# Splitting the first load of x, and reordering the vector engine's masking, query stores and weight split at the start of each layer, with matching waits on the tensor engine

A Trainium2 kernel in raw Bass, reviewed for correctness before it was run.

## The reference

~~~python
import numpy as np
import jax
import jax.numpy as jnp
def _softmax(x, axis=-1):
    return jax.nn.softmax(x, axis=axis)
def _gelu(x):
    return jax.nn.gelu(x, approximate=True)
def _silu(x):
    return jax.nn.silu(x)
def _sigmoid(x):
    return jax.nn.sigmoid(x)
def _layernorm(x, axis=-1, eps=1e-05):
    m = jnp.mean(x, axis=axis, keepdims=True)
    v = jnp.var(x, axis=axis, keepdims=True)
    return (x - m) / jnp.sqrt(v + eps)
def _scatter_add(tgt, idx, src, axis=0):
    return tgt.at[idx].add(src)
def _segment_sum(src, seg, n):
    return jax.ops.segment_sum(src, seg, n)
kernel_name = 'mk_adj_resnorm_d1_adj_r2_e16536'
def setup_inputs(seed: int=0):
    np.random.seed(seed)
    _w = jnp.asarray
    def _rec_inputs():
        import jax
        import jax.numpy as jnp
        _gk = jax.random.key(seed)
        x = -0.0002928 + 1 * jax.random.normal(jax.random.fold_in(_gk, 1), (2048, 256), jnp.float32)
        _a = jax.random.bernoulli(jax.random.fold_in(_gk, 2), 0.00390625, (2048, 2048))
        _a = jnp.logical_or(_a, jnp.swapaxes(_a, -1, -2))
        _a = jnp.logical_or(_a, jnp.eye(2048, dtype=bool))
        _af = _a.astype(jnp.float32)
        adj = _af
        return (x, adj)
    x, adj = _rec_inputs()
    def _L0_gnn_setup():
        import jax, jax.numpy as jnp
        import numpy as np
        N = 4096
        D = 256
        L = 2
        NEG_SLOPE = 0.01
        def _gat_layer(x, W, adj):
            proj = x @ W
            Wh, Ws = jnp.split(proj, 2, axis=-1)
            scores = Wh @ Ws.T
            a = jax.nn.softmax(scores, axis=-1) * adj
            out = a @ Wh
            out = out + x
            return jax.nn.leaky_relu(out, NEG_SLOPE)
        key = jax.random.key(seed)
        k1, k2, k3 = jax.random.split(key, 3)
        inputs = jax.random.normal(k1, (N, D), dtype=jnp.float32)
        adj = jax.random.randint(k2, (N, N), 0, 2).astype(jnp.float32)
        W_stack = jax.random.normal(k3, (L, D, 2 * D), dtype=jnp.float32) * (1.0 / np.sqrt(D))
        return {'inputs': inputs, 'adj': adj, 'W_stack': W_stack}
    _L0_gnn_all = _L0_gnn_setup()
    _L0_gnn_in = {k: v for k, v in _L0_gnn_all.items() if k in ('W_stack',)}
    del _L0_gnn_all
    return {'x': x, 'adj': adj, 'L0_gnn_W_stack': _L0_gnn_in['W_stack']}
def reference(x, adj, L0_gnn_W_stack):
    import jax
    import jax.numpy as jnp
    def _L0_gnn_ref(inputs, adj, W_stack):
        import jax, jax.numpy as jnp
        import numpy as np
        N = 4096
        D = 256
        L = 2
        NEG_SLOPE = 0.01
        def _gat_layer(x, W, adj):
            proj = x @ W
            Wh, Ws = jnp.split(proj, 2, axis=-1)
            scores = Wh @ Ws.T
            a = jax.nn.softmax(scores, axis=-1) * adj
            out = a @ Wh
            out = out + x
            return jax.nn.leaky_relu(out, NEG_SLOPE)
        x = inputs
        for l in range(W_stack.shape[0]):
            x = _gat_layer(x, W_stack[l], adj)
        return x
    x = _layernorm(x + _L0_gnn_ref(x, adj, L0_gnn_W_stack), axis=-1)
    return x
_drawn_inputs = setup_inputs
def setup_inputs(seed=0):
    import zlib
    import numpy as np
    out = dict(_drawn_inputs(seed))
    spreads = {}
    factors = {}
    for name, (base, spread) in spreads.items():
        noise = np.random.default_rng([zlib.crc32(name.encode()), seed]).standard_normal(out[name].shape)
        drawn = base * np.exp(spread * noise) if base else spread * noise
        out[name] = jnp.asarray(drawn.astype(out[name].dtype))
    for name, factor in factors.items():
        out[name] = (out[name] * factor).astype(out[name].dtype)
    return out
~~~

## The kernel before

This version passed the check below.

~~~python
from contextlib import ExitStack
import concourse.bass as bass
from concourse import mybir
F32 = mybir.dt.float32
F32R = mybir.dt.float32r
ALU = mybir.AluOpType
ACT = mybir.ActivationFunctionType
AX_X = mybir.AxisListType.X
P = 128
BANK = 512
NEG_SLOPE = 0.01
EPS = 1e-05
def gat_resnorm_kernel(nc: bass.Bass, x: bass.AP, adj: bass.AP, W: bass.AP, out: bass.AP):
    N, D = x.shape
    L = W.shape[0]
    T = N // P
    K = D // P
    C = N // BANK
    Q = C
    JB = BANK // P
    TPG = T // C
    X_PARTS = [(0, 2), (2, 5), (5, T)]
    TP_BANKS = 3
    BANK_OF_GROUP = [q % TP_BANKS for q in range(Q)]
    XB = 4
    assert L == 2 and K == 2 and C == 4 and T % 2 == 0 and T >= 8 and 2 * D == BANK
    x_dram = x.rearrange("(t p) d -> p t d", p=P)
    adj_dram = adj.rearrange("(t p) n -> t p n", p=P)
    out_dram = out.rearrange("(t p) d -> t p d", p=P)
    w_dram = W.rearrange("l (k p) c -> l p k c", p=P)
    with ExitStack() as ctx:
        def sb(name, shape, dt=F32):
            return ctx.enter_context(nc.sbuf_tensor(name, shape, dt))
        def sem(name):
            return ctx.enter_context(nc.semaphore(name))
        scores = ctx.enter_context(nc.psum_tensor("scores", [P, C, BANK], F32))
        tp = ctx.enter_context(nc.psum_tensor("tp", [P, TP_BANKS, BANK], F32))
        pv = ctx.enter_context(nc.psum_tensor("pv", [P, BANK], F32))
        ident = sb("ident", [P, P])
        w_raw = sb("w_raw", [P, L, K, 2 * D])
        wa_hi = sb("wa_hi", [P, L, K, D], F32R)
        wa_lo = sb("wa_lo", [P, L, K, D], F32R)
        m_hi = sb("m_hi", [P, L, K, D], F32R)
        m_lo = sb("m_lo", [P, L, K, D], F32R)
        x_all = sb("x_all", [P, L, T, D])
        x_stage = sb("x_stage", [P, 2, D])
        keys_hi = sb("keys_hi", [P, K, N], F32R)
        keys_lo = sb("keys_lo", [P, K, N], F32R)
        wh = sb("wh", [P, T, 2 * D], F32R)
        yT = sb("yT", [P, T, K, P])
        yT_hi = sb("yT_hi", [P, 2, K, P], F32R)
        yT_lo = sb("yT_lo", [P, 2, K, P], F32R)
        adj_sb = sb("adj_sb", [P, 2, N])
        probs = sb("probs", [P, 2, N])
        probsT_hi = sb("probsT_hi", [P, Q, BANK], F32R)
        probsT_lo = sb("probsT_lo", [P, Q, BANK], F32R)
        bank_max = sb("bank_max", [P, 2, C])
        neg_max = sb("neg_max", [P, 2])
        bank_sum = sb("bank_sum", [P, 2, C])
        row_sum = sb("row_sum", [P, 2])
        inv_sum = sb("inv_sum", [P, 2])
        pv_lo = sb("pv_lo", [P, 2, D])
        pv_res = sb("pv_res", [P, 2, D])
        pv_sum = sb("pv_sum", [P, 2, D])
        x_last = sb("x_last", [P, 2, D])
        resid = sb("resid", [P, 2, D])
        stats = sb("stats", [P, 2, nc.vector.BN_STATS_DIM])
        mean_var = sb("mean_var", [P, 2, 2])
        var_eps = sb("var_eps", [P, 2])
        inv_std = sb("inv_std", [P, 2])
        minus_half = sb("minus_half", [P, 1])
        eps = sb("eps", [P, 1])
        normed = sb("normed", [P, 2, D])
        w_loaded = [sem(f"w_loaded{l}") for l in range(L)]
        x_loaded = [sem(f"x_loaded{i}") for i in range(len(X_PARTS))]
        adj_loaded = [sem("adj_loaded0"), sem("adj_loaded1")]
        out_stored = [sem("out_stored0"), sem("out_stored1")]
        consts_ready = sem("consts_ready")
        wa_hi_ready = sem("wa_hi_ready")
        wa_split = sem("wa_split")
        wT_ready = sem("wT_ready")
        wT_hi_ready = sem("wT_hi_ready")
        wT_split = sem("wT_split")
        m_ready = sem("m_ready")
        m_hi_ready = sem("m_hi_ready")
        m_split = sem("m_split")
        x_staged = sem("x_staged")
        xT_ready = sem("xT_ready")
        xT_hi_ready = sem("xT_hi_ready")
        xT_split = sem("xT_split")
        keys_hi_ready = sem("keys_hi_ready")
        keys_lo_ready = sem("keys_lo_ready")
        wh_ready = sem("wh_ready")
        wh_hi_ready = sem("wh_hi_ready")
        wh_split = sem("wh_split")
        y_ready = sem("y_ready")
        y_stored = sem("y_stored")
        yT_hi_ready = sem("yT_hi_ready")
        yT_split = sem("yT_split")
        scores_ready = sem("scores_ready")
        bank_max_ready = sem("bank_max_ready")
        neg_max_ready = sem("neg_max_ready")
        probs_ready = sem("probs_ready")
        row_sum_ready = sem("row_sum_ready")
        inv_sum_ready = sem("inv_sum_ready")
        masked = sem("masked")
        probsT_ready = sem("probsT_ready")
        probsT_hi_ready = sem("probsT_hi_ready")
        probsT_split = sem("probsT_split")
        pv_ready = sem("pv_ready")
        pv_lo_ready = sem("pv_lo_ready")
        pv_res_ready = sem("pv_res_ready")
        pv_sum_ready = sem("pv_sum_ready")
        x_next_ready = sem("x_next_ready")
        resid_ready = sem("resid_ready")
        stats_ready = sem("stats_ready")
        mean_var_ready = sem("mean_var_ready")
        var_eps_ready = sem("var_eps_ready")
        inv_std_ready = sem("inv_std_ready")
        last_sums = sem("last_sums")
        normed_ready = sem("normed_ready")
        xT_hi, xT_lo = (a[:, 0:Q // 2, :].rearrange("p q (t k i) -> p (q t) k i", k=K, i=P)
                        for a in (probsT_hi, probsT_lo))
        def wT(h):
            return (a[:, Q // 2 + h, :].rearrange("p (m k) -> p m k", m=K) for a in (probsT_hi, probsT_lo))
        wT_bank = [[scores[:, 0, :], scores[:, 1, :]], [tp[:, 2, :], pv[:, :]]]
        m_bank = [scores[:, 0, :], tp[:, 0, :]]
        y_bank = [[tp[:, 0, :], tp[:, 1, :]], [tp[:, 2, :], pv[:, :]]]
        wh_bank = [scores[:, 2, 0:D], scores[:, 3, 0:D]]
        def pv_bank(t):
            return scores[:, 0, :] if isinstance(t, int) and t == T - 1 else pv[:, :]
        def by_k(bank):
            return bank.rearrange("p (k i) -> p k i", k=K)
        block = ctx.enter_context(nc.Block())
        @block.sync
        def _(sp):
            def load_adj(t, b):
                sp.dma_start(adj_sb[:, b, :], adj_dram[t]).then_inc(adj_loaded[b], 16)
            def store_out(t, b):
                sp.wait_ge(normed_ready, t + 1)
                sp.dma_start(out_dram[t], normed[:, b, :]).then_inc(out_stored[b], 16)
            def load_x(i):
                part = slice(*X_PARTS[i])
                sp.dma_start(x_all[:, 0, part, :], x_dram[:, part, :]).then_inc(x_loaded[i], 16)
            def load_w(l):
                sp.dma_start(w_raw[:, l, :, :], w_dram[l]).then_inc(w_loaded[l], 16)
            load_x(0)
            load_w(0)
            load_x(1)
            load_x(2)
            for l in range(1, L):
                load_w(l)
            load_adj(0, 0)
            load_adj(1, 1)
            with sp.Fori(1, T // 2) as u:
                for b in range(2):
                    sp.wait_ge(masked, C * (2 * u + b - 1))
                    load_adj(2 * u + b, b)
            for b in range(2):
                sp.wait_ge(masked, C * (T + b - 1))
                load_adj(b, b)
            for b in range(2):
                sp.wait_ge(masked, C * (T + b + 1))
                load_adj(2 + b, b)
            with sp.Fori(2, T // 2) as u:
                for b in range(2):
                    sp.wait_ge(masked, C * (T + 2 * u + b - 1))
                    load_adj(2 * u + b, b)
                    store_out(2 * u + b - 4, b)
            for t in range(T - 4, T):
                store_out(t, t % 2)
            for b in range(2):
                sp.wait_ge(out_stored[b], 16 * (T // 2))
        @block.gpsimd
        def _(pool):
            nc.gpsimd.memset(ident[:], 0.0).then_inc(consts_ready, 1)
            pool.wait_ge(consts_ready, 1)
            nc.gpsimd.affine_select(out=ident[:], in_=ident[:], compare_op=ALU.not_equal, fill=1.0,
                                    base=0, pattern=[[-1, P]], channel_multiplier=1).then_inc(consts_ready, 1)
            nc.gpsimd.memset(minus_half[:], -0.5).then_inc(consts_ready, 1)
            nc.gpsimd.memset(eps[:], EPS).then_inc(consts_ready, 1)
            pool.wait_ge(consts_ready, 4)
            def copy_keys_lo(l, t, i):
                g = l * T + t
                pool.wait_ge(xT_split, g + 1)
                nc.gpsimd.tensor_copy(keys_lo[:, :, bass.ts(t, P)], xT_lo[:, i, :, :].bitcast(F32)
                                      ).then_inc(keys_lo_ready, 1)
            def add_x(l, t, b):
                g = l * T + t
                pool.wait_ge(pv_lo_ready, g + 1)
                nc.gpsimd.tensor_tensor(pv_res[:, b, :], pv_lo[:, b, :], x_all[:, l, t, :],
                                        ALU.add).then_inc(pv_res_ready, 1)
            def add_resid(t, b, reuse):
                pool.wait_ge(x_next_ready, T * (L - 1) + t + 1)
                if reuse:
                    pool.wait_ge(normed_ready, t - 1)
                nc.gpsimd.tensor_tensor(resid[:, b, :], x_last[:, b, :], x_all[:, 0, t, :],
                                        ALU.add).then_inc(resid_ready, 1)
            def inverse_std(t, b):
                pool.wait_ge(mean_var_ready, t + 1)
                nc.gpsimd.tensor_tensor(var_eps[:, b:b + 1], mean_var[:, b, 1:2], eps[:],
                                        ALU.add).then_inc(var_eps_ready, 1)
                pool.wait_ge(var_eps_ready, t + 1)
                nc.gpsimd.tensor_tensor(inv_std[:, b:b + 1], var_eps[:, b:b + 1], minus_half[:],
                                        ALU.pow).then_inc(inv_std_ready, 1)
            for l in range(L):
                last = l == L - 1
                if l == 0:
                    copy_keys_lo(l, 0, 0)
                for t in range(1, XB):
                    copy_keys_lo(l, t, t)
                with pool.Fori(1, T // XB) as u:
                    for i in range(XB):
                        copy_keys_lo(l, XB * u + i, i)
                if not last:
                    with pool.Fori(0, T // 2 - 1) as u:
                        for b in range(2):
                            add_x(l, 2 * u + b, b)
                    add_x(l, T - 2, 0)
                    copy_keys_lo(l + 1, 0, 0)
                    add_x(l, T - 1, 1)
                else:
                    for t in range(4):
                        add_x(l, t, t % 2)
                        if t:
                            inverse_std(t - 1, 1 - t % 2)
                        add_resid(t, t % 2, t >= 2)
                    with pool.Fori(2, T // 2 - 1) as u:
                        for b in range(2):
                            add_x(l, 2 * u + b, b)
                            inverse_std(2 * u + b - 1, 1 - b)
                            add_resid(2 * u + b, b, True)
                    add_x(l, T - 2, 0)
                    inverse_std(T - 3, 1)
                    add_resid(T - 2, 0, True)
                    inverse_std(T - 2, 0)
                    inverse_std(T - 1, 1)
        @block.scalar
        def _(act):
            def wT_round(l, h):
                act.wait_ge(wT_ready, 2 * l + h + 1)
                hi, _ = wT(h)
                nc.scalar.copy(hi, by_k(wT_bank[l][h])).then_inc(wT_hi_ready, 1)
            def m_round(l):
                act.wait_ge(m_ready, l + 1)
                nc.scalar.copy(m_hi[:, l, :, :], by_k(m_bank[l])).then_inc(m_hi_ready, 1)
            def xT_round(l, t, i, reuse):
                g = l * T + t
                act.wait_ge(xT_ready, g + 1)
                if reuse:
                    act.wait_ge(keys_hi_ready, g - XB + 1)
                    act.wait_ge(wh_ready, g - XB + 1)
                nc.scalar.copy(xT_hi[:, i, :, :], by_k(tp[:, i % 2, 0:D])).then_inc(xT_hi_ready, 1)
            def copy_keys_hi(l, t, i):
                act.wait_ge(xT_hi_ready, l * T + t + 1)
                nc.scalar.copy(keys_hi[:, :, bass.ts(t, P)], xT_hi[:, i, :, :].bitcast(F32)
                               ).then_inc(keys_hi_ready, 1)
            def wh_round(l, t, b):
                act.wait_ge(wh_ready, l * T + t + 1)
                nc.scalar.copy(wh[:, t, 0:D], wh_bank[b]).then_inc(wh_hi_ready, 1)
            def scale_pv_lo(l, t, b):
                g = l * T + t
                act.wait_ge(pv_ready, g + 1)
                act.wait_ge(inv_sum_ready, g + 1)
                nc.scalar.activation(pv_lo[:, b, :], pv_bank(t)[:, D:2 * D], ACT.Copy,
                                     scale=inv_sum[:, b:b + 1]).then_inc(pv_lo_ready, 1)
            def probsT_round(l, t, q):
                act.wait_ge(probsT_ready, Q * (l * T + t) + q + 1)
                nc.scalar.copy(probsT_hi[:, q, :], tp[:, BANK_OF_GROUP[q], :]).then_inc(probsT_hi_ready, 1)
            def exponentials(l, t, b):
                g = l * T + t
                act.wait_ge(neg_max_ready, g + 1)
                for c in range(C):
                    nc.scalar.activation(probs[:, b, c * BANK:(c + 1) * BANK], scores[:, c, :], ACT.Exp,
                                         bias=neg_max[:, b:b + 1], accum_out=bank_sum[:, b, c:c + 1]
                                         ).then_inc(probs_ready, 1)
            def first_rounds(l):
                xT_round(l, 0, 0, l > 0)
                xT_round(l, 1, 1, l > 0)
            def keys_step(l, t, i):
                xT_round(l, t + 2, (i + 2) % XB, l > 0 or not (isinstance(t, int) and t + 2 < XB))
                copy_keys_hi(l, t + 1, (i + 1) % XB)
                wh_round(l, t, i % 2)
            first_rounds(0)
            wT_round(0, 0)
            wT_round(0, 1)
            for l in range(L):
                copy_keys_hi(l, 0, 0)
                for t in range(XB):
                    keys_step(l, t, t)
                if l == 0:
                    m_round(0)
                with act.Fori(1, T // XB - 1) as u:
                    for i in range(XB):
                        keys_step(l, XB * u + i, i)
                keys_step(l, T - 4, 0)
                keys_step(l, T - 3, 1)
                copy_keys_hi(l, T - 1, XB - 1)
                wh_round(l, T - 2, 0)
                wh_round(l, T - 1, 1)
                if l == 0:
                    wT_round(1, 0)
                    wT_round(1, 1)
                exponentials(l, 0, 0)
                if l == 0:
                    m_round(1)
                for q in range(Q):
                    probsT_round(l, 0, q)
                exponentials(l, 1, 1)
                with act.Fori(1, T // 2) as u:
                    for b in range(2):
                        s = 2 * u + b
                        scale_pv_lo(l, s - 2, b)
                        for q in range(Q):
                            probsT_round(l, s - 1, q)
                        exponentials(l, s, b)
                probsT_round(l, T - 1, 0)
                probsT_round(l, T - 1, 1)
                scale_pv_lo(l, T - 2, 0)
                probsT_round(l, T - 1, 2)
                probsT_round(l, T - 1, 3)
                if l < L - 1:
                    first_rounds(l + 1)
                scale_pv_lo(l, T - 1, 1)
        @block.vector
        def _(dve):
            def split_wa(l):
                dve.wait_ge(w_loaded[l], 16)
                nc.vector.tensor_copy(wa_hi[:, l, :, :], w_raw[:, l, :, 0:D]).then_inc(wa_hi_ready, 1)
                dve.wait_ge(wa_hi_ready, l + 1)
                nc.vector.tensor_tensor(wa_lo[:, l, :, :], w_raw[:, l, :, 0:D], wa_hi[:, l, :, :].bitcast(F32),
                                        ALU.subtract).then_inc(wa_split, 1)
            def wT_rest(l, h):
                dve.wait_ge(wT_hi_ready, 2 * l + h + 1)
                hi, lo = wT(h)
                nc.vector.tensor_tensor(lo, by_k(wT_bank[l][h]), hi.bitcast(F32),
                                        ALU.subtract).then_inc(wT_split, 1)
            def m_rest(l):
                dve.wait_ge(m_hi_ready, l + 1)
                nc.vector.tensor_tensor(m_lo[:, l, :, :], by_k(m_bank[l]), m_hi[:, l, :, :].bitcast(F32),
                                        ALU.subtract).then_inc(m_split, 1)
            def stage_x(l, t, b, reuse):
                if reuse:
                    dve.wait_ge(xT_ready, l * T + t - 1)
                if l > 0:
                    dve.wait_ge(x_next_ready, (l - 1) * T + t + 1)
                nc.vector.tensor_copy(x_stage[:, b, :], x_all[:, l, t, :]).then_inc(x_staged, 1)
            def xT_rest(l, t, i, reuse):
                g = l * T + t
                if reuse:
                    dve.wait_ge(keys_lo_ready, g - XB + 1)
                dve.wait_ge(xT_hi_ready, g + 1)
                nc.vector.tensor_tensor(xT_lo[:, i, :, :], by_k(tp[:, i % 2, 0:D]),
                                        xT_hi[:, i, :, :].bitcast(F32), ALU.subtract).then_inc(xT_split, 1)
            def wh_rest(l, t, b):
                dve.wait_ge(wh_hi_ready, l * T + t + 1)
                nc.vector.tensor_tensor(wh[:, t, D:2 * D], wh_bank[b], wh[:, t, 0:D].bitcast(F32),
                                        ALU.subtract).then_inc(wh_split, 1)
            def store_y(l, n):
                for k in range(K):
                    dve.wait_ge(y_ready, K * (l * C + n) + k + 1)
                    nc.vector.tensor_copy(yT[:, n * TPG:(n + 1) * TPG, k, :],
                                          y_bank[n % 2][k].rearrange("p (t i) -> p t i", t=TPG)
                                          ).then_inc(y_stored, 1)
            def split_y(l, t, b, reuse):
                g = l * T + t
                if reuse:
                    dve.wait_ge(scores_ready, C * (g - 1))
                if isinstance(t, int) and t == 0:
                    dve.wait_ge(y_stored, K * (l * C + 1))
                if isinstance(t, int) and t == TPG:
                    dve.wait_ge(y_stored, K * (l + 1) * C)
                nc.vector.tensor_copy(yT_hi[:, b, :, :], yT[:, t, :, :]).then_inc(yT_hi_ready, 1)
                dve.wait_ge(yT_hi_ready, g + 1)
                nc.vector.tensor_tensor(yT_lo[:, b, :, :], yT[:, t, :, :], yT_hi[:, b, :, :].bitcast(F32),
                                        ALU.subtract).then_inc(yT_split, 1)
            def maximum(l, t, b, c):
                dve.wait_ge(scores_ready, C * (l * T + t) + c + 1)
                nc.vector.tensor_reduce(bank_max[:, b, c:c + 1], scores[:, c, :], AX_X,
                                        ALU.max).then_inc(bank_max_ready, 1)
            def negate_max(l, t, b):
                dve.wait_ge(bank_max_ready, C * (l * T + t + 1))
                nc.vector.tensor_reduce(neg_max[:, b:b + 1], bank_max[:, b, :], AX_X, ALU.max,
                                        negate=True).then_inc(neg_max_ready, 1)
            def mask(l, t, b):
                g = l * T + t
                dve.wait_ge(adj_loaded[b], 8 * (g - b) + 16)
                for c in range(C):
                    cols = slice(c * BANK, (c + 1) * BANK)
                    dve.wait_ge(probs_ready, C * g + c + 1)
                    nc.vector.tensor_tensor(probs[:, b, cols], probs[:, b, cols], adj_sb[:, b, cols],
                                            ALU.mult).then_inc(masked, 1)
                nc.vector.tensor_reduce(row_sum[:, b:b + 1], bank_sum[:, b, :], AX_X,
                                        ALU.add).then_inc(row_sum_ready, 1)
                dve.wait_ge(row_sum_ready, g + 1)
                nc.vector.reciprocal(inv_sum[:, b:b + 1], row_sum[:, b:b + 1]).then_inc(inv_sum_ready, 1)
            def probsT_rest(l, t, q):
                dve.wait_ge(probsT_hi_ready, Q * (l * T + t) + q + 1)
                nc.vector.tensor_tensor(probsT_lo[:, q, :], tp[:, BANK_OF_GROUP[q], :],
                                        probsT_hi[:, q, :].bitcast(F32), ALU.subtract
                                        ).then_inc(probsT_split, 1)
            def add_values(l, t, b):
                dve.wait_ge(pv_res_ready, l * T + t + 1)
                nc.vector.scalar_tensor_tensor(out=pv_sum[:, b, :], in0=pv_bank(t)[:, 0:D],
                                               scalar=inv_sum[:, b:b + 1], in1=pv_res[:, b, :],
                                               op0=ALU.mult, op1=ALU.add).then_inc(pv_sum_ready, 1)
            def leaky_relu(l, t, b, reuse):
                g = l * T + t
                dve.wait_ge(pv_sum_ready, g + 1)
                if l < L - 1:
                    dst = x_all[:, l + 1, t, :]
                else:
                    dst = x_last[:, b, :]
                    if reuse:
                        dve.wait_ge(resid_ready, t - 1)
                nc.vector.scalar_tensor_tensor(out=dst, in0=pv_sum[:, b, :], scalar=NEG_SLOPE,
                                               in1=pv_sum[:, b, :], op0=ALU.mult, op1=ALU.max
                                               ).then_inc(x_next_ready, 1)
            def statistics(t, b):
                dve.wait_ge(resid_ready, t + 1)
                nc.vector.bn_stats(stats[:, b, :], resid[:, b, :]).then_inc(stats_ready, 1)
            def aggregate(b):
                nc.vector.bn_aggr(mean_var[:, b, :], stats[:, b, :]).then_inc(mean_var_ready, 1)
            def normalise(t, b, reuse):
                if reuse:
                    dve.wait_ge(out_stored[b], 8 * (t - b))
                dve.wait_ge(inv_std_ready, t + 1)
                nc.vector.tensor_scalar(normed[:, b, :], resid[:, b, :], mean_var[:, b, 0:1],
                                        inv_std[:, b:b + 1], ALU.subtract, ALU.mult).then_inc(normed_ready, 1)
            def step(l, s, b, scoring=True, finish=True, split=True):
                first = isinstance(s, int)
                mask(l, s - 1, 1 - b)
                if split:
                    split_y(l, s + 1, 1 - b, True)
                if not scoring:
                    probsT_rest(l, s - 1, 0)
                    probsT_rest(l, s - 1, 1)
                    probsT_rest(l, s - 1, 2)
                    probsT_rest(l, s - 1, 3)
                if finish:
                    add_values(l, s - 2, b)
                    leaky_relu(l, s - 2, b, not (first and s < 4))
                if scoring:
                    for c in range(C - 1):
                        maximum(l, s, b, c)
                    probsT_rest(l, s - 1, 0)
                    probsT_rest(l, s - 1, 1)
                    maximum(l, s, b, C - 1)
                    negate_max(l, s, b)
                if l == L - 1 and not (first and s < 3):
                    normalise(s - 3, 1 - b, not (first and s < 5))
                if l == L - 1 and finish:
                    statistics(s - 2, b)
                    dve.wait_ge(stats_ready, s - 1)
                    if scoring:
                        probsT_rest(l, s - 1, 2)
                    aggregate(b)
                elif scoring:
                    probsT_rest(l, s - 1, 2)
                if scoring:
                    probsT_rest(l, s - 1, 3)
            def last_epilogue(l, b):
                t, g = T - 1, (l + 1) * T - 1
                dve.wait_ge(pv_lo_ready, g + 1)
                nc.vector.scalar_tensor_tensor(out=pv_res[:, b, :], in0=pv_bank(t)[:, 0:D],
                                               scalar=inv_sum[:, b:b + 1], in1=pv_lo[:, b, :],
                                               op0=ALU.mult, op1=ALU.add).then_inc(last_sums, 1)
                dve.wait_ge(last_sums, 1)
                nc.vector.tensor_tensor(pv_sum[:, b, :], pv_res[:, b, :], x_all[:, l, t, :],
                                        ALU.add).then_inc(last_sums, 1)
                dve.wait_ge(last_sums, 2)
                nc.vector.scalar_tensor_tensor(out=x_last[:, b, :], in0=pv_sum[:, b, :], scalar=NEG_SLOPE,
                                               in1=pv_sum[:, b, :], op0=ALU.mult, op1=ALU.max
                                               ).then_inc(last_sums, 1)
                dve.wait_ge(last_sums, 3)
                nc.vector.tensor_tensor(resid[:, b, :], x_last[:, b, :], x_all[:, 0, t, :],
                                        ALU.add).then_inc(last_sums, 1)
                dve.wait_ge(last_sums, 4)
                nc.vector.bn_stats(stats[:, b, :], resid[:, b, :]).then_inc(stats_ready, 1)
            def keys_step(l, t, i, stage=True):
                if stage:
                    stage_x(l, t + 3, (i + 1) % 2, True)
                if not (isinstance(t, int) and t == 0):
                    wh_rest(l, t - 1, (i + 1) % 2)
                xT_rest(l, t + 2, (i + 2) % XB, l > 0 or not (isinstance(t, int) and t + 2 < XB))
            for l in range(L):
                if l == 0:
                    dve.wait_ge(x_loaded[0], 16)
                    stage_x(l, 0, 0, False)
                    stage_x(l, 1, 1, False)
                    split_wa(l)
                    xT_rest(l, 0, 0, False)
                    xT_rest(l, 1, 1, False)
                    dve.wait_ge(x_loaded[1], 16)
                    stage_x(l, 2, 0, True)
                    wT_rest(l, 0)
                    wT_rest(l, 1)
                for t in range(XB):
                    if l == 0 and t + 3 == X_PARTS[2][0]:
                        dve.wait_ge(x_loaded[2], 16)
                    keys_step(l, t, t)
                    if l > 0 and t == 1:
                        add_values(l - 1, T - 1, 1)
                    if l > 0 and t == 2:
                        leaky_relu(l - 1, T - 1, 1, True)
                if l == 0:
                    m_rest(0)
                with dve.Fori(1, T // XB - 1) as u:
                    for i in range(XB):
                        keys_step(l, XB * u + i, i)
                keys_step(l, T - 4, 0)
                keys_step(l, T - 3, 1, stage=False)
                for t in range(T - 3, T):
                    wh_rest(l, t, t % 2)
                if l == 0:
                    wT_rest(1, 0)
                    wT_rest(1, 1)
                store_y(l, 0)
                split_y(l, 0, 0, l > 0)
                split_y(l, 1, 1, l > 0)
                for c in range(C):
                    maximum(l, 0, 0, c)
                negate_max(l, 0, 0)
                for n in range(1, C):
                    store_y(l, n)
                if l == 0:
                    m_rest(1)
                    split_wa(1)
                step(l, 1, 1, finish=False)
                for t in range(2, 6):
                    step(l, t, t % 2)
                with dve.Fori(3, T // 2 - 1) as u:
                    for b in range(2):
                        step(l, 2 * u + b, b)
                step(l, T - 2, 0)
                step(l, T - 1, 1, split=False)
                step(l, T, 0, scoring=False, split=False)
                if l < L - 1:
                    stage_x(l + 1, 0, 0, True)
                    stage_x(l + 1, 1, 1, True)
                    xT_rest(l + 1, 0, 0, True)
                    xT_rest(l + 1, 1, 1, True)
                    stage_x(l + 1, 2, 0, True)
                else:
                    normalise(T - 2, 0, True)
                    last_epilogue(l, 1)
                    dve.wait_ge(stats_ready, T)
                    aggregate(1)
                    normalise(T - 1, 1, True)
        @block.tensor
        def _(pe):
            def transpose_x(l, t, b, reuse):
                g = l * T + t
                pe.wait_ge(x_staged, g + 1)
                if reuse:
                    pe.wait_ge(xT_split, g - 1)
                for k in range(K):
                    mm = nc.tensor.transpose(tp[:, b, k * P:(k + 1) * P], x_stage[:, b, k * P:(k + 1) * P],
                                             ident[:])
                mm.then_inc(xT_ready, 1)
            def transpose_w(l):
                pe.wait_ge(w_loaded[l], 16)
                for h in range(2):
                    for m in range(K):
                        for k in range(K):
                            mm = nc.tensor.transpose(wT_bank[l][h][:, m * D + k * P:m * D + (k + 1) * P],
                                                     w_raw[:, l, k, h * D + m * P:h * D + (m + 1) * P], ident[:])
                    mm.then_inc(wT_ready, 1)
            def make_m(l):
                pe.wait_ge(wT_split, 2 * l + 2)
                (a_hi, a_lo), (b_hi, b_lo) = wT(0), wT(1)
                for k in range(K):
                    rows, dst = slice(k * P, (k + 1) * P), m_bank[l][:, k * D:(k + 1) * D]
                    for m in range(K):
                        nc.tensor.matmul(dst, a_hi[:, m, rows], b_hi[:, m, :], start=(m == 0), stop=False)
                        nc.tensor.matmul(dst, a_hi[:, m, rows], b_lo[:, m, :], start=False, stop=False)
                        mm = nc.tensor.matmul(dst, a_lo[:, m, rows], b_hi[:, m, :], start=False,
                                              stop=(m == K - 1))
                mm.then_inc(m_ready, 1)
            def project(l, t, i, reuse):
                g, b = l * T + t, i % 2
                pe.wait_ge(xT_split, g + 1)
                if reuse:
                    pe.wait_ge(wh_split, g - 1)
                for k in range(K):
                    nc.tensor.matmul(wh_bank[b], xT_hi[:, i, k, :], wa_hi[:, l, k, :], start=(k == 0), stop=False)
                    nc.tensor.matmul(wh_bank[b], xT_hi[:, i, k, :], wa_lo[:, l, k, :], start=False, stop=False)
                    mm = nc.tensor.matmul(wh_bank[b], xT_lo[:, i, k, :], wa_hi[:, l, k, :],
                                          start=False, stop=(k == K - 1))
                mm.then_inc(wh_ready, 1)
            def queries(l, n):
                pe.wait_ge(keys_hi_ready, l * T + (n + 1) * TPG)
                pe.wait_ge(keys_lo_ready, l * T + (n + 1) * TPG)
                if n >= 2:
                    pe.wait_ge(y_stored, K * (l * C + n - 1))
                cols = slice(n * BANK, (n + 1) * BANK)
                for f in range(K):
                    dst, rows = y_bank[n % 2][f], slice(f * P, (f + 1) * P)
                    for k in range(K):
                        nc.tensor.matmul(dst, m_hi[:, l, k, rows], keys_hi[:, k, cols], start=(k == 0), stop=False)
                        nc.tensor.matmul(dst, m_hi[:, l, k, rows], keys_lo[:, k, cols], start=False, stop=False)
                        mm = nc.tensor.matmul(dst, m_lo[:, l, k, rows], keys_hi[:, k, cols],
                                              start=False, stop=(k == K - 1))
                    mm.then_inc(y_ready, 1)
            def score(l, t, b, c):
                for k in range(K):
                    cols = slice(c * BANK, (c + 1) * BANK)
                    nc.tensor.matmul(scores[:, c, :], yT_hi[:, b, k, :], keys_hi[:, k, cols],
                                     start=(k == 0), stop=False)
                    nc.tensor.matmul(scores[:, c, :], yT_hi[:, b, k, :], keys_lo[:, k, cols],
                                     start=False, stop=False)
                    mm = nc.tensor.matmul(scores[:, c, :], yT_lo[:, b, k, :], keys_hi[:, k, cols],
                                          start=False, stop=(k == K - 1))
                mm.then_inc(scores_ready, 1)
            def transpose_probs(l, t, b, q):
                g = l * T + t
                pe.wait_ge(masked, C * g + q + 1)
                bank = BANK_OF_GROUP[q]
                if q >= TP_BANKS:
                    pe.wait_ge(probsT_split, Q * g + q - TP_BANKS + 1)
                elif not (isinstance(t, int) and g == 0):
                    held = max(r for r in range(Q) if BANK_OF_GROUP[r] == bank)
                    pe.wait_ge(probsT_split, Q * (g - 1) + held + 1)
                for j in range(JB):
                    lhs = probs[:, b, (q * JB + j) * P:(q * JB + j + 1) * P]
                    mm = nc.tensor.transpose(tp[:, bank, j * P:(j + 1) * P], lhs, ident[:])
                mm.then_inc(probsT_ready, 1)
            def weigh(l, t, q):
                g = l * T + t
                pe.wait_ge(probsT_split, Q * g + q + 1)
                bank = pv_bank(t)
                if q == 0 and not (isinstance(t, int) and t in (0, T - 1)):
                    pe.wait_ge(pv_sum_ready, g)
                for j in range(JB):
                    first, final = q == 0 and j == 0, q == Q - 1 and j == JB - 1
                    rows = q * JB + j
                    hi, lo = (a[:, q, j * P:(j + 1) * P] for a in (probsT_hi, probsT_lo))
                    def with_lo():
                        nc.tensor.matmul(bank[:, 0:D], lo, wh[:, rows, 0:D], start=False, stop=False)
                    if final:
                        with_lo()
                    mm = nc.tensor.matmul(bank, hi, wh[:, rows, :], start=first, stop=final)
                    if not final:
                        with_lo()
                if q == Q - 1:
                    mm.then_inc(pv_ready, 1)
            def step(l, s, b):
                g = l * T + s
                pe.wait_ge(yT_split, g + 1)
                for c in range(C):
                    if c == C - 1:
                        transpose_probs(l, s - 1, 1 - b, 0)
                        transpose_probs(l, s - 1, 1 - b, 1)
                    pe.wait_ge(probs_ready, C * (g - 1) + c + 1)
                    score(l, s, b, c)
                value_rest(l, s - 1, 1 - b, s)
            def value_rest(l, t, b, s):
                transpose_probs(l, t, b, 2)
                weigh(l, t, 0)
                transpose_probs(l, t, b, 3)
                weigh(l, t, 1)
                weigh(l, t, 2)
                if isinstance(s, int) and s == T - 1:
                    transpose_probs(l, T - 1, 1, 0)
                    transpose_probs(l, T - 1, 1, 1)
                if isinstance(s, int) and s == T and l < L - 1:
                    transpose_x(l + 1, 0, 0, True)
                    transpose_x(l + 1, 1, 1, True)
                weigh(l, t, 3)
            def keys_step(l, t, i):
                transpose_x(l, t + 2, i % 2, True)
                project(l, t, i, l > 0 or not (isinstance(t, int) and t < 2))
            pe.wait_ge(consts_ready, 2)
            transpose_x(0, 0, 0, False)
            transpose_x(0, 1, 1, False)
            transpose_w(0)
            pe.wait_ge(wa_split, 1)
            for l in range(L):
                for t in range(XB):
                    keys_step(l, t, t)
                if l == 0:
                    make_m(0)
                with pe.Fori(1, T // XB - 1) as u:
                    for i in range(XB):
                        keys_step(l, XB * u + i, i)
                keys_step(l, T - 4, 0)
                keys_step(l, T - 3, 1)
                project(l, T - 2, 2, True)
                project(l, T - 1, 3, True)
                if l == 0:
                    transpose_w(1)
                pe.wait_ge(m_split, l + 1)
                queries(l, 0)
                if l == 0:
                    pe.wait_ge(wT_split, 4)
                queries(l, 1)
                pe.wait_ge(yT_split, l * T + 1)
                for c in range(C):
                    if c == 2:
                        pe.wait_ge(wh_split, (l + 1) * T)
                    pe.wait_ge(keys_hi_ready, l * T + (c + 1) * TPG)
                    pe.wait_ge(keys_lo_ready, l * T + (c + 1) * TPG)
                    score(l, 0, 0, c)
                for n in range(2, C):
                    queries(l, n)
                if l == 0:
                    pe.wait_ge(y_stored, K * (C - 1))
                    make_m(1)
                step(l, 1, 1)
                with pe.Fori(1, T // 2 - 1) as u:
                    for b in range(2):
                        step(l, 2 * u + b, b)
                step(l, T - 2, 0)
                step(l, T - 1, 1)
                value_rest(l, T - 1, 1, T)
_INS = ['x', 'adj', 'L0_gnn_W_stack']
_OUTS = [((2048, 256), 'float32')]
def kernel(**inputs):
    import numpy as _np
    import concourse.bacc as _bacc
    from concourse import mybir as _mybir
    from concourse.bass_utils import run_bass_kernel_spmd as _run
    nc = _bacc.Bacc("TRN2", target_bir_lowering=False, num_devices=1)
    arrays, args = {}, []
    for name in _INS:
        a = _np.ascontiguousarray(inputs[name])
        arrays[f"in_{name}_dram"] = a
        args.append(nc.dram_tensor(f"in_{name}_dram", a.shape, _mybir.dt.from_np(a.dtype), kind="ExternalInput").ap())
    for i, (shape, dtype) in enumerate(_OUTS):
        dt = _mybir.dt.from_np(_np.dtype(dtype))
        args.append(nc.dram_tensor(f"out_{i}_dram", shape, dt, kind="ExternalOutput").ap())
    gat_resnorm_kernel(nc, *args)
    r = _run(nc, [arrays], core_ids=[0])
    got = tuple(r.results[0][f"out_{i}_dram"] for i in range(len(_OUTS)))
    return got[0]
~~~

## The change

The change shortens two critical paths. The first two row tiles of x now arrive by separate DMAs, so staging and transposing tile 0 can begin before tile 1 has landed. At the start of each layer the vector engine masks the first tile's probabilities before it stores the last block of queries, and the split of layer 1's projection weights moves behind the first full step. The tensor engine now waits explicitly on `y_stored` and `m_split` before it transposes the first tile's probabilities, an order that `masked` used to imply.

~~~diff
--- before.py
+++ after.py
@@ -18,9 +18,9 @@
     C = N // BANK
     Q = C
     JB = BANK // P
     TPG = T // C
-    X_PARTS = [(0, 2), (2, 5), (5, T)]
+    X_PARTS = [(0, 1), (1, 2), (2, 5), (5, T)]
     TP_BANKS = 3
     BANK_OF_GROUP = [q % TP_BANKS for q in range(Q)]
     XB = 4
     assert L == 2 and K == 2 and C == 4 and T % 2 == 0 and T >= 8 and 2 * D == BANK
@@ -144,11 +144,12 @@
                 sp.dma_start(x_all[:, 0, part, :], x_dram[:, part, :]).then_inc(x_loaded[i], 16)
             def load_w(l):
                 sp.dma_start(w_raw[:, l, :, :], w_dram[l]).then_inc(w_loaded[l], 16)
             load_x(0)
+            load_x(1)
             load_w(0)
-            load_x(1)
             load_x(2)
+            load_x(3)
             for l in range(1, L):
                 load_w(l)
             load_adj(0, 0)
             load_adj(1, 1)
@@ -426,11 +427,12 @@
                     dve.wait_ge(out_stored[b], 8 * (t - b))
                 dve.wait_ge(inv_std_ready, t + 1)
                 nc.vector.tensor_scalar(normed[:, b, :], resid[:, b, :], mean_var[:, b, 0:1],
                                         inv_std[:, b:b + 1], ALU.subtract, ALU.mult).then_inc(normed_ready, 1)
-            def step(l, s, b, scoring=True, finish=True, split=True):
+            def step(l, s, b, scoring=True, finish=True, split=True, masking=True):
                 first = isinstance(s, int)
-                mask(l, s - 1, 1 - b)
+                if masking:
+                    mask(l, s - 1, 1 - b)
                 if split:
                     split_y(l, s + 1, 1 - b, True)
                 if not scoring:
                     probsT_rest(l, s - 1, 0)
@@ -486,19 +488,20 @@
             for l in range(L):
                 if l == 0:
                     dve.wait_ge(x_loaded[0], 16)
                     stage_x(l, 0, 0, False)
+                    dve.wait_ge(x_loaded[1], 16)
                     stage_x(l, 1, 1, False)
                     split_wa(l)
                     xT_rest(l, 0, 0, False)
                     xT_rest(l, 1, 1, False)
-                    dve.wait_ge(x_loaded[1], 16)
+                    dve.wait_ge(x_loaded[2], 16)
                     stage_x(l, 2, 0, True)
                     wT_rest(l, 0)
                     wT_rest(l, 1)
                 for t in range(XB):
-                    if l == 0 and t + 3 == X_PARTS[2][0]:
-                        dve.wait_ge(x_loaded[2], 16)
+                    if l == 0 and t + 3 == X_PARTS[3][0]:
+                        dve.wait_ge(x_loaded[3], 16)
                     keys_step(l, t, t)
                     if l > 0 and t == 1:
                         add_values(l - 1, T - 1, 1)
                     if l > 0 and t == 2:
@@ -520,14 +523,17 @@
                 split_y(l, 1, 1, l > 0)
                 for c in range(C):
                     maximum(l, 0, 0, c)
                 negate_max(l, 0, 0)
-                for n in range(1, C):
+                for n in range(1, C - 1):
                     store_y(l, n)
+                mask(l, 0, 0)
+                store_y(l, C - 1)
                 if l == 0:
                     m_rest(1)
+                step(l, 1, 1, finish=False, masking=False)
+                if l == 0:
                     split_wa(1)
-                step(l, 1, 1, finish=False)
                 for t in range(2, 6):
                     step(l, t, t % 2)
                 with dve.Fori(3, T // 2 - 1) as u:
                     for b in range(2):
@@ -615,8 +621,11 @@
             def transpose_probs(l, t, b, q):
                 g = l * T + t
                 pe.wait_ge(masked, C * g + q + 1)
                 bank = BANK_OF_GROUP[q]
+                if isinstance(t, int) and t == 0:
+                    pe.wait_ge(y_stored, K * (l + 1) * C)
+                    pe.wait_ge(m_split, 2)
                 if q >= TP_BANKS:
                     pe.wait_ge(probsT_split, Q * g + q - TP_BANKS + 1)
                 elif not (isinstance(t, int) and g == 0):
                     held = max(r for r in range(Q) if BANK_OF_GROUP[r] == bank)
~~~

## The check

The check is the build for the chip, then a run in the instruction-level simulator with its race detector on. The run must end, and the outputs must be finite and agree with the reference within bounds. The ways it can end:

A. it passes
B. a data race: two accesses to the same memory (SBUF, PSUM or DRAM) that nothing orders, a PSUM bank conflict among them
C. a semaphore race: a wait that different increments can meet, or an increment or clear that is not ordered with a wait and can change what the wait sees
D. deadlock or hang: instructions wait on each other for ever, whether the build finds the cycle, the simulator stops, or the run times out
E. NaN or inf turns up in an output or on the way
F. wrong values: finite, but they differ from the reference by more than the check allows
G. a read of memory that was never written or still holds another tile's data, or an access out of bounds
H. the build refuses the kernel: no space, an operand or instruction that the hardware rules do not allow, or a check of the builder such as low-precision accumulation
I. the chip stops the program with an error

## The review, before the run

Constants: T=16, C=Q=4, K=2, TPG=4, XB=4.

**PSUM reuse after moving `mask(l, 0, 0)` (least trusted place).** Vector order used to be store_y(1..3), m_rest(1), split_wa(1), mask. So `masked` told the tensor engine that every query bank and `m_bank[1]` had been drained. Now mask runs before `store_y(l, C - 1)` and `m_rest(1)`, and `masked` no longer says so. The banks to check are:
- tp[0] holds y block 2 (f=0), then `m_bank[1]`. It is read by scalar `m_round(1)` and vector `m_rest(1)`, and next written by the transpose of q=0.
- tp[1] holds y block 2 (f=1), and is next written by q=1.
- tp[2] and pv hold y block 3. They are next written by q=2 and by `weigh(l, 0, 0)`.

The new `pe.wait_ge(y_stored, K * (l + 1) * C)` asks for 8 in layer 0 and 16 in layer 1. Vector adds exactly 8 per layer, so all four blocks are stored. `pe.wait_ge(m_split, 2)` is met only by `m_rest(1)`. That instruction follows `dve.wait_ge(m_hi_ready, 2)`, so the scalar read of tp[0] is covered too. In layer 1 the value is already 2. The waits sit before the first transpose, and the tensor queue is in order, so `weigh` into pv is covered. The guard `isinstance(t, int) and t == 0` holds, because tile 0 is only reached through the static `step(l, 1, 1)`.

**Deadlock.**
- Mask needs `probs_ready` 1..4 of tile 0. Scalar issues those after `neg_max_ready`, which vector gives earlier. Scalar's `m_round(1)` comes after the exponentials.
- `make_m(1)` waits `y_stored` 6, met by `store_y(l, 2)`, which is still before mask.
- `queries(l, 3)` needs 4 stores of its layer, also before mask, so `store_y(3)` gets its `y_ready`.
- `m_rest(1)` then follows. The tensor engine issues scores c=0..2 before it blocks on the new waits, and vector reaches them without needing those transposes. No cycle.
- In layer 1, mask needs `adj_loaded[0]` ≥ 144. Eight layer-0 loads give 128, and the ninth is released at masked 60. Safe.

**Counts.** `masking=False` on `step(l, 1, 1)` offsets the direct call, so `masked` still rises by 4 per tile and `row_sum_ready` and `inv_sum_ready` by 1.

**Buffers in the moved code.**
- `split_y(l, 2, 0, True)` reads block 0, already waited for through `y_stored`. It overwrites yT_hi buffer 0 only after the tile-0 `scores_ready`.
- The wait for all blocks at t == TPG remains.
- Layer 1's mask overwrites inv_sum column 0 after scalar's `scale_pv_lo(0, 14, 0)`, which precedes the exponentials it waits for.
- The wT aliases in probsT q=2,3 are read by `make_m(1)` before the transposes in tensor order. Safe.

**split_wa(1) moved.** The tensor engine waits only `wa_split` ≥ 1, met by `split_wa(0)`. Layer 1's `project` waits on a later vector `xT_split`, which follows `split_wa(1)` in program order. Safe.

**x loads.** There are four parts and four semaphores, each with one DMA. Tile 0 waits x_loaded[0], tile 1 waits x_loaded[1], and tiles 2–4 wait x_loaded[2]. The loop test `t + 3 == X_PARTS[3][0]` is true at t=2, just before tile 5 is staged. Later gpsimd reads of x_all are ordered through staging. The one-tile slices keep matching shapes [128, 1, 256].

**Numerics.** No arithmetic or accumulation order changes. One more semaphore stays below the 256 on the core, of which some are reserved.

Chances: A 93%, B 3%, C 1%, D 1.5%, E 0.3%, F 0.5%, G 0.3%, H 0.3%, I 0.1%.

Forecast: A

## The result

The version passed the check.

## An earlier try

An earlier version of this change failed with a data race:

~~~text
PsumBankConflict: PSUM bank conflict (core 0): Activation READ(tp) and the earlier PE WRITE(tp) both use PSUM bank 4, partitions 0-31, and nothing orders them: the earlier instruction is PE instruction #259 and engine Activation is only synchronized with PE instructions through #240. Two engines may not access one 2048-byte PSUM bank within the same 32-partition quadrant at the same time, reads included and whether or not their bytes overlap (here partitions 0-127 on PE and 0-127 on Activation): the bank is one single-ported RAM per partition and the hardware does not arbitrate. On trn2 the NEFF runs to completion and NRT reports TRAINIUM_NC_ERROR_TYPE_PSUM_COLLISION (NRT_EXEC_COMPLETED_WITH_ERR, code 1004), a colliding read can return corrupted data and a colliding Activation or DVE write is mostly dropped; measured for every pairing of a PE write, an Activation read or write and a DVE read or write in one block, clean across quadrants and across banks. Order the two with a semaphore wait, or put them on different banks. (neuron-cc's scheduler fences such pairs, in a pass concourse does not run; Tile serializes the accesses to each PSUM bank.)
[cut]
~~~

From that version to this one:

~~~diff
--- before.py
+++ after.py
@@ -622,6 +622,9 @@
                 g = l * T + t
                 pe.wait_ge(masked, C * g + q + 1)
                 bank = BANK_OF_GROUP[q]
+                if isinstance(t, int) and t == 0:
+                    pe.wait_ge(y_stored, K * (l + 1) * C)
+                    pe.wait_ge(m_split, 2)
                 if q >= TP_BANKS:
                     pe.wait_ge(probsT_split, Q * g + q - TP_BANKS + 1)
                 elif not (isinstance(t, int) and g == 0):
~~~

## Which parts matter

Each of these was run through the same check:

- the change without its part at lines 494 to 494 (from `dve.wait_ge(x_loaded[1], 16)`) of the kernel before: failed with a data race ("RaceCondition: Single-core race (core 0) / READ(x_all) without proper synchronization with prior op WRITE(x_all) that updates x_loaded2 to 16, but this READ only waited on x_loaded2 >= 0. The prior op is SDMA packets on HWDGE queue of SP (qSPDynamicHW) engines 0,1,2,3,4,5,6,7,8,9,10,11,12,13,14,15 (#3 on engine 0). / Prior Instruction I-55 :  SP DMACopy out=[dt.float32@x_all_set+512:[[8192, 128], [256, 3], [1, 256]]] in=[dt.float32@in_x_dram_set+65536:[[256, 128], [32768, 3], [1, 256]]] queue=qSPDynamicHW mode=Copy oob_is_err=True cce_op=AluOpType.bypass")
- the change without its part at lines 499 to 500 (from `if l == 0 and t + 3 == X_PARTS[2][0]:`) of the kernel before: failed with a data race ("RaceCondition: Single-core race (core 0) / READ(x_all) without proper synchronization with prior op WRITE(x_all) that updates x_loaded3 to 16, but this READ only waited on x_loaded3 >= 0. The prior op is SDMA packets on HWDGE queue of SP (qSPDynamicHW) engines 0,1,2,3,4,5,6,7,8,9,10,11,12,13,14,15 (#4 on engine 0). / Prior Instruction I-56 :  SP DMACopy out=[dt.float32@x_all_set+1280:[[8192, 128], [256, 11], [1, 256]]] in=[dt.float32@in_x_dram_set+163840:[[256, 128], [32768, 11], [1, 256]]] queue=qSPDynamicHW mode=Copy oob_is_err=True cce_op=AluOpType.by")
- the change without its part at lines 524 to 619 (from `for n in range(1, C):`) of the kernel before: passed the check

## Why

**Bank tp[0] at the start of layer 0.** This place carried the most risk, and the earlier try decides it. Before the change, vector ran `store_y` for blocks 1 to 3, `m_rest(1)` and `split_wa(1)`, and only then masked tile 0. So `pe.wait_ge(masked, C * g + q + 1)` also told the tensor engine that `m_bank[1]`, which is `tp[:, 0, :]`, had been drained. With `mask(l, 0, 0)` moved ahead of `m_rest(1)`, `masked` no longer says that.

The earlier try lacked only the two waits in `transpose_probs` and failed on PSUM bank 4. Its instruction numbers can be counted out if waits are not numbered:
- Startup: 4 transposes of x and 8 of w, giving 12.
- Four `keys_step` calls of 8 each give 44, and `make_m(0)` gives 56.
- `Fori(1, 3)` runs 2 trips of 4 × 8, giving 120. Two more steps give 136, two `project` calls 148, and `transpose_w(1)` 156.
- `queries` 0 and 1 give 180, four scores 204, `queries` 2 and 3 give 228, and `make_m(1)` gives 240.
- Scores c=0..2 of tile 1 take 18, giving 258.

PE #240 is then the last matmul of `make_m(1)`, and #259 is the first transpose of q=0 into tp[0]. The scalar read synchronised through #240 is `m_round(1)`, which waits on `m_ready`.

`pe.wait_ge(m_split, 2)` closes this. Only `m_rest(1)` brings `m_split` to 2, and it runs after `dve.wait_ge(m_hi_ready, l + 1)` with l=1. So the scalar copy and the vector subtract have both read tp[0] before #259 may write it.

**Bank tp[2] in layer 1.** There `m_split` is already 2 and protects nothing. `store_y(1, 3)` reads tp[2] after tile 0 is masked, and q=2 then transposes into tp[2]. `pe.wait_ge(y_stored, K * (l + 1) * C)` asks for 16, which is every store of both layers. In layer 0, `m_rest(1)` follows `store_y(0, 3)` on vector, so `m_split` probably covers that case too. No run drops one wait and keeps the other.

**No cycle.** All `queries` and `make_m(1)` stand before `step(l, 1, 1)` on the tensor engine. On vector, `store_y(l, 2)` stands before the moved mask, so the `y_stored` value of 6 that `make_m(1)` needs arrives. Vector needs no transpose of tile 0 to reach `store_y(l, C - 1)` and `m_rest(1)`.

**Counts.** `masking=False` on `step(l, 1, 1, ...)` balances the direct `mask(l, 0, 0)`, so each tile still adds 4 to `masked`. A second mask would shift every later `masked` value; not run.

**The x loads.** Both changed waits on the x loads need their new indices:
- With the old `x_loaded[1]` before `stage_x(l, 2, 0, True)`, the check reported a read that "only waited on x_loaded2 >= 0".
- With the old test, `X_PARTS[2][0]` is now 2 while `t + 3` runs from 3 to 6. The wait is never emitted, and the check reported the race on `x_loaded3`.

**split_wa(1).** Layer 1's `project` waits on an `xT_split` that vector raises after `split_wa(1)`.

**Not settled.** The reordering with its waits is an independent part, since the change without it also passed. No run shows that it saves time. Omitting the new wait before `stage_x(l, 1, 1, False)` was not run.

## On a chip

The Trainium skill's page "PSUM — Partial Sum Buffer" says the chip does not arbitrate accesses by two engines to one bank and quadrant and reports a collision as an error, so the orderings above must hold on silicon at any timing. The pass supports that through the race detector, but no chip run is shown. Nothing shown says whether the earlier start and the earlier mask make the kernel faster.

## The review in hindsight

The forecast was right. The deciding step was to notice that `masked` had stood in for "every query bank and `m_bank[1]` had been drained", then to list each bank with its last reader and next writer. The review named tp[0] with scalar `m_round(1)` as a reader, which is the conflict the earlier try reported. It closed that with "That instruction follows `dve.wait_ge(m_hi_ready, 2)`, so the scalar read of tp[0] is covered too." It also checked that `m_split` is already 2 in layer 1, which leaves `y_stored` ≥ 16 as the wait that matters there. On the x loads it evaluated `t + 3 == X_PARTS[3][0]` at t=2, the spot where the run with the old index failed. No real flaw stands out.

## What to carry to other kernels

When an instruction that raises a semaphore moves earlier on its engine, list everything its increment used to imply through program order, and give each item that now comes later its own wait where no other wait already covers it. Include readers on a third engine: here the bank's scalar reader was covered only through the vector instruction that waits on it. When a list of DMA parts gains an entry, recheck every index and every build-time test on that list, because a test that is never true drops its wait without any message until a race check runs.
